# A change to a kernel

A Trainium2 kernel in raw Bass. Each change is traced through the code before it is run; then its result is given, and at the end why.

## The inputs

From the reference program:

~~~python
kernel_name = 'mk_decoder_preln_d2_seqx_r8_05be36'
~~~

The reference program's inputs, by name, type and shape:

~~~text
x: float32 [16, 64, 256]
ctx_1024: float32 [16, 64, 128]
mask_BxS2_bf1: bool [16, 64]
L0_attn_W_in: float32 [1280, 256]
L0_attn_W_dt: float32 [512, 128]
L0_attn_b_dt: float32 [512]
L0_attn_conv_w: float32 [512, 1, 4]
L0_attn_conv_b: float32 [512]
L0_attn_A_log: float32 [512, 16]
L0_attn_D_param: float32 [512]
L0_attn_W_out: float32 [256, 512]
L0_xattn_Wq: float32 [256, 2048]
L0_xattn_Wk: float32 [128, 2048]
L0_xattn_Wv: float32 [128, 2048]
L0_xattn_Wo: float32 [2048, 256]
L0_xattn_gq: float32 [128]
L0_xattn_gk: float32 [128]
L0_ffn_w_router: float32 [2, 256]
L0_ffn_w_fc: float32 [2, 1024, 256]
L0_ffn_w_proj: float32 [2, 256, 1024]
L1_attn_Wqkv: float32 [768, 256]
L1_attn_b_qkv: float32 [768]
L1_attn_Wout: float32 [256, 256]
L1_attn_b_out: float32 [256]
L1_xattn_Wq: float32 [256, 2048]
L1_xattn_Wk: float32 [128, 1024]
L1_xattn_Wv: float32 [128, 1024]
L1_xattn_Wo: float32 [2048, 256]
L1_ffn_w_gate: float32 [1024, 256]
L1_ffn_w_up: float32 [1024, 256]
L1_ffn_w_down: float32 [256, 1024]
~~~

## The kernel

This version passes the check below. Parts that the changes do not touch are left out, as marked.

~~~python
from contextlib import ExitStack
import concourse.bass as bass
from concourse import mybir
F32 = mybir.dt.float32
BF16 = mybir.dt.bfloat16
U8 = mybir.dt.uint8
ALU = mybir.AluOpType
ACT = mybir.ActivationFunctionType
AX = mybir.AxisListType
B, S, D = 16, 64, 256
TOK = B * S
NT = TOK // 128
KH = D // 128
HALF = TOK // 2
# ... lines 15 to 17 left out
CD, HD, NH = 128, 128, 16
# ... lines 19 to 26 left out
QSCALE = float(HD) ** -0.5
# ... lines 28 to 30 left out
        self.sem, self.n = sem, 0
# ... lines 32 to 35 left out
def work_turns(order):
    seen, turns = {"act": 0, "dve": 0}, {}
    for w, (job, by) in enumerate(order):
        seen[by] += 1
        turns[job] = (w, by, seen[by])
    return turns
def program(nc, io, out):
    ctx = ExitStack()
    with ctx:
        def sb(name, shape, dt=F32):
            return ctx.enter_context(nc.sbuf_tensor(name, shape, dt))
        sems = {}
        def sem(name):
            if name not in sems:
                sems[name] = ctx.enter_context(nc.semaphore(name))
            return sems[name]
        ident = sb("ident", [128, 128])
# ... lines 53 to 57 left out
        xn = sb("xn", [128, NT, D])
        xnT = sb("xnT", [128, KH, TOK])
        ctxT = sb("ctxT", [128, TOK])
        ctxn = sb("ctxn", [128, NT, CD])
# ... lines 62 to 68 stand in the diff
        qkb = sb("qkb", [128, 4])
        ps = ctx.enter_context(nc.psum_tensor("ps", [128, 8, 512], F32))
        region = {"A": sb("region_a", [128, 48 * 256]), "B": sb("region_b", [128, 48 * 256]),
                  "C": sb("region_c", [128, 64 * 256])}
        def view(name, kb, shape, dt=F32, rows=128):
            size = 4 if dt == F32 else 2 if dt == BF16 else 1
            n = 1
            for d in shape:
                n *= d
            a = int(kb * 256)
            words = n * size // 4
            v = region[name][0:rows, a:a + words]
            if dt != F32:
                v = v.bitcast(dt)
            if len(shape) == 2:
                v = v.rearrange("p (a b) -> p a b", b=shape[1])
            if len(shape) == 3:
                v = v.rearrange("p (a b c) -> p a b c", b=shape[1], c=shape[2])
# ... lines 87 to 93 stand in the diff
        m_wout = view("B", 16, [NK, D])
        m_sb = view("B", 20, [2, TOK], BF16, 96)
        m_sc = view("B", 24, [4, TOK], BF16, 96)
        m_part = [view("B", 32 + 2 * i, [TOK], BF16) for i in range(3)]
# ... lines 98 to 108 left out
        wq = view("A", 0, [KH, NH * HD])
        wk = view("A", 16, [NH * HD])
# ... lines 111 to 115 left out
        wo1 = view("A", 24, [NH, D])
        wvo = view("C", 0, [NH, D])
# ... lines 118 to 140 stand in the diff
        a_bv = view("A", 44, [D])
        a_bo = view("A", 45, [D])
        a_q = view("C", 0, [KH, TOK])
        a_k = view("C", 8, [KH, TOK])
        a_v = view("C", 16, [NT, D])
# ... lines 146 to 151 stand in the diff
        t_up_q = t_wq[1].rearrange("p (k n) -> p k n", k=KH)
        t_down_q = t_wq[2].rearrange("p (k n) -> p k n", k=HB)
# ... lines 154 to 161 left out
        def tiles2(a):
            return ps[:, a, :].rearrange("p (t n) -> p t n", t=2)
        def pair(a):
            return ps[:, a:a + 2, :].rearrange("p a n -> p (a n)")
        def spread(col8):
            return col8.unsqueeze(2).to_broadcast([128, NT, S])
        def head_order(layer):
# ... lines 169 to 193 stand in the diff
                              (a_log, "a_log"), (mpar, "mpar"), (head_mask, "head_mask")):
                load(dst[:], io[name], "ld_const")
            load(small[:, 3:5], io["g"], "ld_const")
            load(qkb[:, :], io["a_bqk"], "ld_const")
# ... lines 198 to 205 left out
            for k in range(-1, NK):
                sp.wait_ge(sem("m_parts"), k + 2)
                if k < 0:
# ... lines 209 to 211 left out
                    sp.wait_ge(sem("ld_sb"), 96)
                else:
                    if k > 0:
                        sp.wait_ge(sem("m_c"), DST * k)
# ... lines 216 to 239 stand in the diff
            sp.wait_ge(sem("st_out"), 16 * NT)
        @block.gpsimd
        def _(pool):
            step = Counted(sem("pool_step"))
            for h in range(NH):
# ... lines 245 to 247 left out
                pool.tensor_scalar(a_qm[h % 2], a_q[:, h // 8, :], head_mask[:, h % 8:h % 8 + 1], None,
                                   ALU.mult).then_inc(sem("a_qm"), 1)
            pool.wait_ge(sem("t_ws"), 1)
            for i in range(3):
# ... lines 252 to 255 left out
                pool.tensor_scalar(t_wq[i], t_w[i], MAGIC, None, ALU.subtract).then_inc(sem("t_wq"), 1)
        @block.scalar
        def _(act):
            step = Counted(sem("act_step"))
            def after(ins):
# ... lines 261 to 269 stand in the diff
                        act.activation(xnT[:, :, 256 * g:256 * g + 256], tiles2(g), ACT.Copy)\
                            .then_inc(sem("ln_T"), 1)
# ... lines 272 to 274 left out
            act.wait_ge(sem("ready"), 1)
            norm_rows(0)
            act.wait_ge(sem("ld_const"), 160)
            act.activation(a_log[:, :, :], a_log[:, :, :], ACT.Exp).then_inc(sem("m_aexp"), 1)
            def split(bank, rows):
                p0, p1 = m_part[0][0:rows], m_part[1][0:rows]
                act.activation(p0, pair(bank)[0:rows], ACT.Copy).then_inc(sem("m_p0"), 1)
            for k in range(NK):
                base = 6 + 4 * (k - 1) if k else 0
                if k == 0:
                    act.wait_ge(sem("m_proj"), 1)
                    act.activation(m_dtl, pair(0), ACT.Copy).then_inc(sem("m_dtl"), 1)
# ... lines 287 to 289 left out
                    act.activation(m_part[1][0:64], m_rest[0:64], ACT.Copy).then_inc(sem("m_p1"), 1)
# ... lines 291 to 305 left out
                act.activation(m_dbu[0], pair(4), ACT.Identity, bias=mpar[:, k, 7:8]).then_inc(sem("m_dtx"), 1)
                after(act.activation(m_dbu[1], pair(4), ACT.Abs, bias=mpar[:, k, 7:8]))
                after(act.activation(m_hc[0], m_dbu[1], ACT.Exp, scale=-1.0))
                act.activation(m_hc[1], m_hc[0], ACT.Ln, bias=one_col).then_inc(sem("m_ln"), 1)
                act.wait_ge(sem("m_delta"), k + 1)
                for n in range(DST):
# ... lines 312 to 314 left out
                    act.activation(m_da[n % 2][:, :, 1:S], m_delta[:, :, 1:S], ACT.Exp,
                                   scale=a_log[:, k, n:n + 1]).then_inc(sem("m_da"), 1)
            def cross(layer):
                turns, tag = TURNS[layer], f"x{layer}"
                filled, freed = sem(tag + "_filled"), sem(tag + "_free_act")
                def bank(job):
                    w = turns[job][0]
                    act.wait_ge(filled, w + 1)
                    return ps[:, 6 + w % 2, :]
                if layer == 1:
                    for i in range(NH // 2):
                        b = bank(("wqk", i, 0))
                        act.activation(wqk[:, 2 * i:2 * i + 2].rearrange("p a b c -> p (a b c)"), b,
# ... lines 328 to 370 stand in the diff
            norm_rows(2)
            act.wait_ge(sem("f_ld"), 1)
            act.activation(small[:, 24:32], small[:, 16:24], ACT.Exp, scale=-1.0).then_inc(sem("f_e"), 1)
            for n in range(4 * HB):
# ... lines 375 to 377 left out
                act.activation(f_act[n % 4], f_leaky[n % 2], ACT.Square).then_inc(sem("f_act"), 1)
            norm_rows(3)
            for n in range(8):
                act.wait_ge(sem("a_proj"), n + 1)
                dst = (a_q if n < 4 else a_k)[:, n // 2 % 2, HALF * (n % 2):HALF * (n % 2) + HALF]
                act.activation(dst, ps[:, 4 + n % 4, :], ACT.Identity, bias=qkb[:, n // 2:n // 2 + 1])\
                    .then_inc(sem("a_qk"), 1)
# ... lines 385 to 394 stand in the diff
                act.activation(a_oT[:, :, 256 * g:256 * g + 256], tiles2(4 + g), ACT.Copy)\
                    .then_inc(sem("a_oT"), 1)
            norm_rows(4)
# ... lines 398 to 417 left out
        def _(pe):
            def norm_rows(ln):
                for g in range(4):
                    pe.wait_ge(sem("ln_xn"), 8 * ln + 2 * g + 2)
                    for k in range(KH):
                        for a in range(2):
                            last = pe.transpose(tiles2(g)[:, k, 128 * a:128 * a + 128],
                                                xn[:, 2 * g + a, 128 * k:128 * k + 128], ident[:, :])
                    last.then_inc(sem("ln_tr"), 1)
                pe.wait_ge(sem("ln_T"), 4 * ln + 4)
# ... lines 428 to 492 left out
                last.then_inc(sem("m_out"), 1)
            def cross(layer):
                turns, tag = TURNS[layer], f"x{layer}"
                by_turn = {w: (by, n) for w, by, n in turns.values()}
                pe.wait_ge(sem("ld_" + tag), 96 if layer == 0 else 64)
                def bank(job):
                    w = turns[job][0]
                    if w >= 2:
                        by, n = by_turn[w - 2]
                        pe.wait_ge(sem(f"{tag}_free_{by}"), n)
                    return ps[:, 6 + w % 2, :]
                filled = sem(tag + "_filled")
                wv_h, wo_h = (wvT, wo) if layer == 0 else (wvT1, wo1)
                for i in range(NH // 2):
# ... lines 507 to 511 left out
                    last.then_inc(filled, 1)
                if layer == 1:
                    for i in range(NH // 2):
                        b = bank(("wqk", i, 0))
                        for a in range(2):
                            for k in range(KH):
                                c = (2 * a + k) * 128
# ... lines 519 to 601 stand in the diff
            norm_rows(2)
            pe.wait_ge(sem("ld_f"), 48)
# ... lines 604 to 651 left out
            for i in range(NH + 3):
                if i < NH:
                    pe.wait_ge(sem("a_qm"), i + 1)
                    pe.wait_ge(sem("a_qk"), 8)
                    if i >= 2:
                        pe.wait_ge(sem("a_t"), i - 1)
# ... lines 658 to 663 left out
                if i >= 3:
                    h = i - 3
                    pe.wait_ge(sem("a_pT"), h + 1)
                    pe.wait_ge(sem("a_v"), 4)
                    for r in range(2):
                        for j in range(4):
# ... lines 670 to 676 stand in the diff
                if 2 <= i < NH + 2:
                    h = i - 2
                    pe.wait_ge(sem("a_p"), h + 1)
                    if h >= 1:
# ... lines 681 to 687 stand in the diff
                pe.wait_ge(sem("a_o"), 4)
                for k in range(KH):
# ... lines 690 to 693 left out
            for t in range(NT):
# ... lines 695 to 698 left out
                last.then_inc(sem("a_out"), 1)
            norm_rows(4)
            pe.wait_ge(sem("t_abs"), 3)
            pe.matmul(ps[:, 4, 0:3], ones[:, :], small[:, 8:11], start=True, stop=True).then_inc(sem("t_sum"), 1)
# ... lines 703 to 740 left out
        def _(dve):
            step = Counted(sem("dve_step"))
# ... lines 743 to 764 stand in the diff
            dve.wait_ge(sem("ld_const"), 160)
            dve.tensor_scalar(mpar[:, :, 7:8], mpar[:, :, 6:7], 2.0, None, ALU.mult).then_inc(sem("m_b2"), 1)
# ... lines 767 to 776 left out
            for k in range(NK):
# ... lines 778 to 788 left out
                for lag in range(1, DCONV):
                    ins = dve.scalar_tensor_tensor(out=acc[:, :, lag:], in0=raw[:, :, :S - lag],
# ... lines 791 to 808 left out
                for n in range(DST):
                    u = DST * k + n
                    dve.wait_ge(sem("m_b"), u + 1)
                    dve.tensor_tensor(m_dbu[n % 2], pair(2 * (n % 2)), m_du, ALU.mult).then_inc(sem("m_dbu"), 1)
                    dve.wait_ge(sem("m_dbu"), u + 1)
                    dve.wait_ge(sem("m_da"), u + 1)
                    dve.tensor_tensor_scan(m_h[n % 2], m_da[n % 2].rearrange("p b t -> p (b t)"), m_dbu[n % 2], 0.0,
                                           ALU.mult, ALU.add).then_inc(sem("m_scan"), 1)
# ... lines 817 to 820 left out
                    dve.tensor_tensor(m_hc[n % 2], pair(4), m_h[n % 2], ALU.mult).then_inc(sem("m_hc"), 1)
                dve.wait_ge(sem("m_y"), DST * (k + 1))
                dve.scalar_tensor_tensor(out=m_yg[:, k, :], in0=m_u, scalar=mpar[:, k, 5:6], in1=pair(6),
                                         op0=ALU.mult, op1=ALU.add).then_inc(sem("m_yd"), 1)
# ... lines 825 to 837 stand in the diff
                def bank(job):
                    w = turns[job][0]
                    dve.wait_ge(filled, w + 1)
                    return ps[:, 6 + w % 2, :]
# ... lines 842 to 892 stand in the diff
            dve.wait_ge(sem("f_logit"), 1)
            after(dve.tensor_copy(dlt, lg[:, :, 0]))
            dve.tensor_tensor(dlt, dlt, lg[:, :, 1], ALU.subtract).then_inc(sem("f_diff"), 1)
# ... lines 896 to 904 left out
            for n in range(4 * HB):
# ... lines 906 to 910 left out
                dve.tensor_tensor(f_leaky[n % 2], h, f_neg[n % 2], ALU.add).then_inc(sem("f_leaky"), 1)
                for m in ([n - 3] if n % HB == 3 and n > 3 else []) + ([n] if n == 4 * HB - 1 else []):
# ... lines 913 to 915 left out
                    for t in range(4):
                        tt = 4 * c + t
                        ins = dve.scalar_tensor_tensor(out=x[:, tt, :], in0=tiles2(2 * e + t // 2)[:, t % 2, :],
                                                       scalar=w_e[e][:, tt:tt + 1], in1=x[:, tt, :],
                                                       op0=ALU.mult, op1=ALU.add)
# ... lines 921 to 928 stand in the diff
                dve.wait_ge(sem("a_vproj"), j + 1)
                dve.tensor_tensor(a_v[:, 2 * j:2 * j + 2, :], tiles2(j),
                                  a_bv.unsqueeze(1).to_broadcast([128, 2, D]), ALU.add).then_inc(sem("a_v"), 1)
            for t in range(NT):
                ins = dve.tensor_tensor(x[:, t, :], x[:, t, :], a_bo, ALU.add)
            after(ins)
            tops = [small[:, 56:64], small[:, 64:72]]
# ... lines 936 to 948 stand in the diff
                                         op0=ALU.mult, op1=ALU.add).then_inc(sem("a_t"), 1)
                dve.wait_ge(sem("a_t"), h + 1)
                after(dve.tensor_reduce(tops[h % 2], t, AX.X, ALU.max))
                if h >= 2:
                    dve.wait_ge(sem("a_tr"), h - 1)
                dve.tensor_tensor(t, t, spread(tops[h % 2]), ALU.subtract).then_inc(sem("a_shift"), 1)
# ... lines 955 to 957 left out
            for g in range(4):
                r, j0 = g // 2, 2 * (g % 2)
# ... lines 960 to 968 stand in the diff
                    .then_inc(sem("t_abs"), 1)
            ws, iws = small[:, 16:19], small[:, 19:22]
# ... lines 971 to 982 stand in the diff
            after(dve.tensor_reduce(xs, xn[:, :, :], AX.X, ALU.max, apply_absolute_value=True))
            after(dve.tensor_scalar(xs, xs, 1.0 / 127.0, EPS, ALU.mult, ALU.add))
            after(dve.reciprocal(xrs, xs))
            for t in range(NT):
                ins = dve.tensor_scalar(t_xr[:, t, :], xn[:, t, :], xrs[:, t:t + 1], 127.0, ALU.mult, ALU.min)
            after(ins)
            after(dve.tensor_scalar(t_xr, t_xr, -128.0, MAGIC, ALU.max, ALU.add))
            dve.tensor_scalar(t_xq, t_xr, MAGIC, None, ALU.subtract).then_inc(sem("t_xq"), 1)
            after(dve.tensor_scalar(g_sc, xs, ws[:, 0:1], None, ALU.mult))
            dve.tensor_scalar(u_sc, xs, ws[:, 1:2], None, ALU.mult).then_inc(sem("t_sc"), 1)
            dve.wait_ge(sem("t_sc"), 1)
            hs, hr, dn = small[:, 72:80], small[:, 80:88], small[:, 88:96]
            for t in range(NT + 1):
                if t < NT:
                    h = t_h[t % 2]
                    dve.wait_ge(sem("t_gate"), t + 1)
                    dve.scalar_tensor_tensor(out=h, in0=pair(2), scalar=u_sc[:, t:t + 1], in1=t_gate[t % 2],
                                             op0=ALU.mult, op1=ALU.mult).then_inc(sem("t_prod"), 1)
# ... lines 1001 to 1016 left out
def layouts(i):
# ... lines 1018 to 1034 left out
    ctxn = ctx.reshape(4, 2, 2, S, CD).transpose(1, 3, 0, 2, 4).reshape(128, NT, CD)
# ... lines 1036 to 1070 left out
def kernel(**inputs):
# ... lines 1072 to 1075 left out
    arrays, io = {}, {}
    for name, a in layouts({k: np.asarray(v) for k, v in inputs.items()}).items():
        arrays[f"in_{name}"] = a
        io[name] = nc.dram_tensor(f"in_{name}", a.shape, mybir.dt.from_np(a.dtype), kind="ExternalInput").ap()
# ... lines 1080 to 1083 left out
~~~

## The check

Each version is built for the chip and then run in the instruction-level simulator with its race detector on. The run must end, and the outputs must be finite and agree with the reference within bounds. A version can fail by a data race, a semaphore race, a deadlock, NaN or inf, wrong values, a read of memory that it has not written, or a refusal by the build. The simulator fills memory that was never written with NaN and refuses most reads of bytes that still belong to an earlier tile.

## Change 1, to the kernel above

~~~diff
--- before.py
+++ after.py
@@ -62,7 +62,7 @@
         stats = sb("stats", [128, NT, 6])
         mv = sb("mv", [128, NT, 2])
         rstd = sb("rstd", [128, NT])
-        small = sb("small", [128, 96])
+        small = sb("small", [128, 160])
         head_mask = sb("head_mask", [128, 8])
         a_log = sb("a_log", [128, NK, DST])
         mpar = sb("mpar", [128, NK, 8])
@@ -87,7 +87,6 @@
             return v
         eps_col = small[:, 0:1]
         one_col = small[:, 1:2]
-        zero_col = small[:, 2:3]
         gq_col, gk_col, g_col = small[:, 3:4], small[:, 4:5], small[:, 5:6]
         m_win = view("B", 0, [KH, M_COLS])
         m_wdt = view("B", 14, [DI])
@@ -118,23 +117,23 @@
         k_gain = view("C", 16, [TOK])
         k_sq = view("C", 20, [TOK])
         k_rn = view("C", 24, [TOK])
-        k_T = view("C", 28, [TOK])
+        k_T = [view("C", 28 + 4 * i, [TOK]) for i in range(2)]
+        q_sq = view("C", 36, [TOK])
         wqk = view("C", 16, [NH, KH, CD])
-        q_T = view("C", 32, [TOK])
-        q_sq = view("C", 36, [TOK])
-        sm_t = [view("C", 40 + 4 * i, [NT, S]) for i in range(2)]
-        sm_e = [view("C", 42 + 4 * i, [NT, S]) for i in range(2)]
-        p_T = view("C", 48, [4, 128])
-        o_T = view("C", 50, [TOK])
-        mask_add = view("C", 54, [NT, S])
-        mask_f = view("C", 56, [NT, S])
-        mask_u8 = view("C", 58, [NT, S], U8)
+        mask_add = view("C", 32, [B, S])
+        mask_f = view("C", 36, [B, S])
+        q_T = view("C", 40, [2 * TOK])
+        sm_t = view("C", 48, [B, S])
+        sm_e = view("C", 52, [B, S])
+        mask_u8 = view("C", 52, [B, S], U8)
+        o_T = view("C", 56, [2, TOK])
+        p_T = view("B", 44, [2, 512])
         f_fc = view("B", 0, [KH, 2 * HID])
         f_proj = view("B", 16, [2 * HB, D])
         f_neg = [view("C", 2 * i, [HALF]) for i in range(2)]
         f_leaky = [view("C", 4 + 2 * i, [HALF]) for i in range(2)]
         f_act = [view("C", 8 + 2 * i, [HALF]) for i in range(4)]
-        f_router = view("C", 60, [KH, 2])
+        f_router = view("B", 40, [KH, 2])
         a_wqkv = view("B", 32, [KH, 3 * D])
         a_wout = view("B", 38, [KH, D])
         a_bias = view("A", 40, [NH, S])
@@ -146,6 +145,9 @@
         a_qm = [view("C", 24 + 4 * i, [TOK]) for i in range(2)]
         a_o = view("C", 0, [NT, D])
         a_oT = view("C", 8, [KH, TOK])
+        a_t = [view("C", 40 + 4 * i, [NT, S]) for i in range(2)]
+        a_e = [view("C", 42 + 4 * i, [NT, S]) for i in range(2)]
+        a_pT = view("C", 48, [4, 128])
         t_w = [view("B", 8 * i, [2048]) for i in range(3)]
         t_wq = [view("B", kb, [2048], BF16) for kb in (24, 28, 40)]
         t_gate_q = t_wq[0].rearrange("p (k n) -> p k n", k=KH)
@@ -169,25 +171,26 @@
             order = [(("wvo", i, 0), "dve") for i in range(NH // 2)]
             if layer == 1:
                 order += [(("wqk", i, 0), "act") for i in range(NH // 2)]
-            for i in range(NH + 2):
-                if i < NH:
-                    order += [(("q", i, c), "act") for c in range(2)]
-                    if layer == 0:
-                        order += [(("k", i, c), "act") for c in range(2)]
-                        order += [(("ss", i, c), "act") for c in range(2)]
-                        order += [(("qn", i, 0), "act")]
-                if 1 <= i <= NH:
-                    order += [(("o", i - 1, r), "dve") for r in range(2)]
+            for i in range(NH // 2 + 1):
+                if i < NH // 2:
+                    for a in range(2):
+                        order += [(("q", 2 * i + a, c), "act") for c in range(2)]
+                        if layer == 0:
+                            order += [(("k", 2 * i + a, c), "act") for c in range(2)]
+                            order += [(("ss", 2 * i + a, c), "act") for c in range(2)]
+                            order += [(("qn", 2 * i + a, 0), "act")]
+                if i >= 1:
+                    order += [(("pT", i - 1, a), "dve") for a in range(2)]
+                    order += [(("o", i - 1, n), "act") for n in range(4)]
             return order
         TURNS = [work_turns(head_order(0)), work_turns(head_order(1))]
-        NTURNS = [len(t) for t in TURNS]
         block = ctx.enter_context(nc.Block())
         @block.sync
         def _(sp):
             def load(dst, src, name):
                 sp.dma_start(dst, src).then_inc(sem(name), 16)
-            for t in range(NT):
-                load(x[:, t, :], io["x"][:, t, :], "ld_x")
+            for g in range(4):
+                load(x[:, 2 * g:2 * g + 2, :], io["x"][:, 2 * g:2 * g + 2, :], f"ld_rows{g}")
             for k in range(KH):
                 load(m_win[:, k, :], io["m_win"][:, k, :], "ld_m")
             for dst, name in ((ident, "ident"), (ones, "ones"), (identb, "identb"), (sel_c, "sel_c"), (sel_b, "sel_b"),
@@ -216,24 +219,22 @@
                     for part in range(3):
                         for a in range(4):
                             load(m_sc[32 * part:32 * part + 32, a, :], m_part[part][32 * a:32 * a + 32, :], "ld_sc")
-            sp.wait_ge(sem("x_done"), 1)
+            sp.wait_ge(sem("ln_xn"), 2 * NT)
             for name, dst in (("f_router", f_router), ("f_fc", f_fc), ("f_proj", f_proj)):
                 load(dst, io[name], "ld_f")
             load(a_wqkv, io["a_wqkv"], "ld_a")
             load(a_wout, io["a_wout"], "ld_a")
-            sp.wait_ge(sem("x_done"), 2)
+            sp.wait_ge(sem("ln_xn"), 3 * NT)
             load(a_bias, io["a_bias"], "ld_a")
             load(a_bv, io["a_bv"].partition_broadcast(128), "ld_a")
             load(a_bo, io["a_bo"].partition_broadcast(128), "ld_a")
             for name, dst in (("x1_wvT", wvT1), ("x1_wo", wo1), ("x1_wqT", wqT1), ("x1_wkT", wkT1)):
                 load(dst, io[name], "ld_x1")
-            sp.wait_ge(sem("x_done"), 3)
+            sp.wait_ge(sem("ln_xn"), 4 * NT)
             for i, name in enumerate(("t_gate", "t_up", "t_down")):
                 load(t_w[i], io[name], "ld_t")
-            sp.wait_ge(sem("x_done"), 4)
-            for s in range(2):
-                m = io["mask"].rearrange("(p s) k -> s p k", s=2)[s]
-                load(mask_u8[64 * s:64 * s + 64, :, :], m.partition_broadcast(64), "ld_x1m")
+            sp.wait_ge(sem("ln_xn"), 5 * NT)
+            load(mask_u8, io["mask"].partition_broadcast(128), "ld_x1m")
             for t in range(NT):
                 sp.wait_ge(sem("y_done"), t + 1)
                 sp.dma_start(out[:, t, :], x[:, t, :]).then_inc(sem("st_out"), 16)
@@ -261,9 +262,11 @@
                 step.on(ins)
                 act.wait_ge(step.sem, step.n)
             def norm_rows(ln, transposed=True):
-                act.wait_ge(sem("ln_var"), ln + 1)
-                after(act.activation(rstd[:, :], mv[:, :, 1], ACT.Ln, bias=eps_col))
-                act.activation(rstd[:, :], rstd[:, :], ACT.Exp, scale=-0.5).then_inc(sem("ln_rstd"), 1)
+                for g in range(4):
+                    act.wait_ge(sem("ln_var"), 4 * ln + g + 1)
+                    r = rstd[:, 2 * g:2 * g + 2]
+                    after(act.activation(r, mv[:, 2 * g:2 * g + 2, 1], ACT.Ln, bias=eps_col))
+                    act.activation(r, r, ACT.Exp, scale=-0.5).then_inc(sem("ln_rstd"), 1)
                 if transposed:
                     for g in range(4):
                         act.wait_ge(sem("ln_tr"), 4 * ln + g + 1)
@@ -328,43 +331,57 @@
                                        ACT.Copy).then_inc(freed, 1)
                 def exps(i):
                     act.wait_ge(sem(tag + "_shift"), i + 1)
-                    act.activation(sm_e[0], sm_t[0], ACT.Exp).then_inc(sem(tag + "_exp"), 1)
-                for i in range(NH + 1):
-                    if i < NH:
-                        for c in range(2):
-                            cs = slice(c * HALF, c * HALF + HALF)
-                            b = bank(("q", i, c))
-                            if layer == 0:
-                                act.activation(q_sq[:, cs], b, ACT.Square)
-                            act.activation(q_T[:, cs], b, ACT.Copy).then_inc(freed, 1)
-                            if c == 0 and i >= 1:
-                                exps(i - 1)
-                    else:
-                        exps(i - 1)
-                    if i < NH and layer == 0:
-                        for c in range(2):
-                            cs = slice(c * HALF, c * HALF + HALF)
-                            b = bank(("k", i, c))
-                            act.activation(k_sq[:, cs], b, ACT.Square)
-                            act.activation(k_gain[:, cs], b, ACT.Copy, scale=g_col).then_inc(freed, 1)
+                    act.activation(sm_e, sm_t, ACT.Exp).then_inc(sem(tag + "_exp"), 1)
+                def queries(h):
+                    for c in range(2):
+                        b = bank(("q", h, c))
+                        if layer == 0:
+                            act.activation(q_sq[:, c * HALF:c * HALF + HALF], b, ACT.Square)
+                            a = h % 2 * TOK + c * HALF
+                            act.activation(q_T[:, a:a + HALF], b, ACT.Copy).then_inc(freed, 1)
+                        else:
+                            dst = q_T.rearrange("p (b a q) -> p b a q", a=2, q=S)[:, 8 * c:8 * c + 8, h % 2, :]
+                            act.activation(dst, b.rearrange("p (b q) -> p b q", q=S), ACT.Copy).then_inc(freed, 1)
+                def keys(h):
+                    if h >= 1:
+                        act.wait_ge(sem("x0_kT"), 2 * h)
+                    for c in range(2):
+                        cs = slice(c * HALF, c * HALF + HALF)
+                        b = bank(("k", h, c))
+                        act.activation(k_sq[:, cs], b, ACT.Square)
+                        act.activation(k_gain[:, cs], b, ACT.Copy, scale=g_col).then_inc(freed, 1)
+                def norms(h):
+                    for c in range(2):
+                        cs = slice(c * HALF, c * HALF + HALF)
+                        b = bank(("ss", h, c))
+                        act.activation(k_rn[:, cs], b, ACT.Ln, scale=1.0 / HD, bias=eps_col).then_inc(freed, 1)
+                        act.wait_ge(freed, turns[("ss", h, c)][2])
+                        act.activation(k_rn[:, cs], k_rn[:, cs], ACT.Exp, scale=-0.5).then_inc(sem("x0_rk"), 1)
+                    b = bank(("qn", h, 0))
+                    lnq = small[:, 96 + 8 * (h % 2):104 + 8 * (h % 2)]
+                    act.activation(lnq, b[:, 0:8], ACT.Ln, scale=1.0 / HD, bias=eps_col).then_inc(freed, 1)
+                    act.wait_ge(freed, turns[("qn", h, 0)][2])
+                    if h >= 2:
+                        act.wait_ge(sem("x0_t"), h // 2)
+                    act.activation(small[:, 112 + 8 * (h % 2):120 + 8 * (h % 2)], lnq, ACT.Exp, scale=-0.5)\
+                        .then_inc(sem("x0_rq"), 1)
+                for i in range(NH // 2 + 1):
+                    for a in range(2):
+                        h = 2 * i + a
+                        if h < NH:
+                            queries(h)
+                        if i >= 1 and a == 0:
+                            exps(i - 1)
+                        if h < NH and layer == 0:
+                            keys(h)
+                            norms(h)
                     if i >= 1:
-                        act.wait_ge(sem(tag + "_tr"), i)
-                        act.activation(p_T, ps[:, 5, :].rearrange("p (a b) -> p a b", a=4), ACT.Copy)\
-                            .then_inc(sem(tag + "_pT"), 1)
-                    if i < NH and layer == 0:
-                        for c in range(2):
-                            cs = slice(c * HALF, c * HALF + HALF)
-                            b = bank(("ss", i, c))
-                            act.activation(k_rn[:, cs], b, ACT.Ln, scale=1.0 / HD, bias=eps_col).then_inc(freed, 1)
-                            act.wait_ge(freed, turns[("ss", i, c)][2])
-                            act.activation(k_rn[:, cs], k_rn[:, cs], ACT.Exp, scale=-0.5)\
-                                .then_inc(sem("x0_rk"), 1)
-                        b = bank(("qn", i, 0))
-                        act.activation(small[:, 40:48], b[:, 0:8], ACT.Ln, scale=1.0 / HD, bias=eps_col)\
-                            .then_inc(freed, 1)
-                        act.wait_ge(freed, turns[("qn", i, 0)][2])
-                        act.activation(small[:, 48:56], small[:, 40:48], ACT.Exp, scale=-0.5)\
-                            .then_inc(sem("x0_rq"), 1)
+                        for n in range(4):
+                            b = bank(("o", i - 1, n))
+                            r, jh = n % 2, n // 2
+                            dst = o_T.rearrange("p a (j r n) -> p r a j n", r=2, n=128)[:, r, :, 2 * jh:2 * jh + 2]
+                            act.activation(dst, b.rearrange("p (a j n) -> p a j n", a=2, j=2), ACT.Copy)\
+                                .then_inc(freed, 1)
             norm_rows(1)
             act.wait_ge(sem("x0_g"), 1)
             cross(0)
@@ -385,10 +402,10 @@
             for i in range(NH + 2):
                 if i < NH:
                     act.wait_ge(sem("a_shift"), i + 1)
-                    act.activation(sm_e[i % 2], sm_t[i % 2], ACT.Exp).then_inc(sem("a_exp"), 1)
+                    act.activation(a_e[i % 2], a_t[i % 2], ACT.Exp).then_inc(sem("a_exp"), 1)
                 if i >= 2:
                     act.wait_ge(sem("a_tr"), i - 1)
-                    act.activation(p_T, ps[:, 5, :].rearrange("p (a b) -> p a b", a=4), ACT.Copy)\
+                    act.activation(a_pT, ps[:, 5, :].rearrange("p (a b) -> p a b", a=4), ACT.Copy)\
                         .then_inc(sem("a_pT"), 1)
             for g in range(4):
                 act.wait_ge(sem("a_otr"), g + 1)
@@ -519,83 +536,98 @@
                                 last = pe.matmul(b[:, c:c + 128], wqT1[:, 2 * i + a, 128 * k:128 * k + 128],
                                                  wkT1[:, i, :], start=True, stop=True)
                         last.then_inc(filled, 1)
-                def queries(i):
+                def queries(h):
                     for c in range(2):
-                        b = bank(("q", i, c))
+                        b = bank(("q", h, c))
                         for k in range(KH):
-                            w = wq[:, k, HD * i:HD * i + HD] if layer == 0 else wqk[:, i, k, :]
+                            w = wq[:, k, HD * h:HD * h + HD] if layer == 0 else wqk[:, h, k, :]
                             last = pe.matmul(b, w, xnT[:, k, c * HALF:c * HALF + HALF],
                                              start=(k == 0), stop=(k == KH - 1))
                         last.then_inc(filled, 1)
-                def keys(i):
+                def keys(h):
                     for c in range(2):
-                        b = bank(("k", i, c))
-                        pe.matmul(b, wk[:, HD * i:HD * i + HD], ctxT[:, c * HALF:c * HALF + HALF],
+                        b = bank(("k", h, c))
+                        pe.matmul(b, wk[:, HD * h:HD * h + HD], ctxT[:, c * HALF:c * HALF + HALF],
                                   start=True, stop=True).then_inc(filled, 1)
-                def norms(i):
+                def norms(h):
                     for c in range(2):
-                        b = bank(("ss", i, c))
-                        pe.wait_ge(sem("x0_free_act"), turns[("k", i, c)][2])
+                        b = bank(("ss", h, c))
+                        pe.wait_ge(sem("x0_free_act"), turns[("k", h, c)][2])
                         pe.matmul(b, ones[:, :], k_sq[:, c * HALF:c * HALF + HALF],
                                   start=True, stop=True).then_inc(filled, 1)
-                    b = bank(("qn", i, 0))
+                    b = bank(("qn", h, 0))
                     for t in range(NT):
                         last = pe.matmul(b[:, t:t + 1], q_sq[:, 128 * t:128 * t + 128], ones[:, 0:1],
                                          start=True, stop=True)
                     last.then_inc(filled, 1)
                 def scores(i):
-                    pe.wait_ge(sem(tag + "_free_act"), turns[("q", i, 1)][2])
-                    if layer == 0:
-                        pe.wait_ge(sem("x0_kT"), 2 * i + 2)
+                    pe.wait_ge(sem(tag + "_free_act"), turns[("q", 2 * i + 1, 1)][2])
                     if i >= 1:
                         pe.wait_ge(sem(tag + "_t"), i)
-                    kk = k_T if layer == 0 else ctxT
-                    for b in range(B):
-                        last = pe.matmul(ps[64 * (b % 2):64 * (b % 2) + 64, 4, S * (b // 2):S * (b // 2) + S],
-                                         q_T[:, S * b:S * b + S], kk[:, S * b:S * b + S], start=True, stop=True)
+                    if layer == 0:
+                        for a in range(2):
+                            pe.wait_ge(sem("x0_kT"), 2 * (2 * i + a) + 2)
+                            for b in range(B):
+                                q = a * TOK + S * b
+                                last = pe.matmul(ps[64 * (b % 2):64 * (b % 2) + 64, 4 + a,
+                                                    S * (b // 2):S * (b // 2) + S],
+                                                 q_T[:, q:q + S], k_T[a][:, S * b:S * b + S], start=True, stop=True)
+                    else:
+                        for b in range(B):
+                            j, r, s = b // 4, b // 2 % 2, b % 2
+                            c = S * (4 * j + 2 * s + r)
+                            last = pe.matmul(pair(4)[:, c:c + S], q_T[:, 128 * b:128 * b + 128],
+                                             ctxT[:, S * b:S * b + S], start=True, stop=True)
                     last.then_inc(sem(tag + "_s"), 1)
                 def turn_probs(i):
                     pe.wait_ge(sem(tag + "_p"), i + 1)
-                    if i >= 1:
-                        pe.wait_ge(sem(tag + "_pT"), i)
-                    for j in range(4):
-                        last = pe.transpose(ps[:, 5, 128 * j:128 * j + 128],
-                                            sm_t[1][:, 2 * j:2 * j + 2, :].rearrange("p a b -> p (a b)"), ident[:, :])
-                    last.then_inc(sem(tag + "_tr"), 1)
+                    for a in range(2):
+                        b = bank(("pT", i, a))
+                        for m in range(4):
+                            c = 8 * a + 2 * m
+                            last = pe.transpose(b[:, 128 * m:128 * m + 128],
+                                                sm_t[:, c:c + 2, :].rearrange("p a b -> p (a b)"), ident[:, :])
+                        last.then_inc(filled, 1)
                 def context(i):
-                    pe.wait_ge(sem(tag + "_pT"), i + 1)
-                    for r in range(2):
-                        b = bank(("o", i, r))
-                        for j in range(4):
-                            for s in range(2):
-                                c = (2 * j + s) * S
-                                last = pe.matmul(b[:, c:c + S], ctxn[64 * r:64 * r + 64, 2 * j + s, :],
-                                                 p_T[64 * r:64 * r + 64, j, 64 * s:64 * s + 64],
-                                                 start=True, stop=True)
+                    pe.wait_ge(sem(tag + "_free_dve"), turns[("pT", i, 1)][2])
+                    for n in range(4):
+                        b = bank(("o", i, n)).rearrange("p (a m q) -> p a m q", a=2, m=4)
+                        r, jh = n % 2, n // 2
+                        for m in range(4):
+                            js = 4 * jh + m
+                            if layer == 0:
+                                mov = p_T[64 * r:64 * r + 64, :, S * js:S * js + S]
+                            else:
+                                mov = p_T.rearrange("p c (m a q) -> p (c m) a q", a=2, q=S)[64 * r:64 * r + 64, js]
+                            last = pe.matmul(b[:, :, m, :], ctxn[64 * r:64 * r + 64, js, :], mov,
+                                             start=True, stop=True)
                         last.then_inc(filled, 1)
                 def project_out(i):
-                    pe.wait_ge(sem(tag + "_free_dve"), turns[("o", i, 1)][2])
                     for t in range(NT):
-                        last = pe.matmul(tiles2(t // 2)[:, t % 2, :], o_T[:, 128 * t:128 * t + 128], wvo[:, i, :],
-                                         start=(i == 0 and t % 2 == 0), stop=(i == NH - 1),
-                                         skip_group_check=True)
-                    last.then_inc(sem(tag + "_out"), 1)
-                for i in range(NH + 2):
-                    if i < NH:
-                        queries(i)
-                        if layer == 0:
-                            keys(i)
-                    if i >= 2:
-                        project_out(i - 2)
-                    if 1 <= i <= NH:
+                        if t % 2 == 0:
+                            pe.wait_ge(sem(tag + "_free_act"), turns[("o", i, 3)][2])
+                        for a in range(2):
+                            last = pe.matmul(tiles2(t // 2)[:, t % 2, :], o_T[:, a, 128 * t:128 * t + 128],
+                                             wvo[:, 2 * i + a, :], start=(i == 0 and a == 0 and t % 2 == 0),
+                                             stop=(i == NH // 2 - 1 and a == 1), skip_group_check=True)
+                        if t % 2 and i == NH // 2 - 1:
+                            last.then_inc(sem(tag + "_out"), 1)
+                for i in range(NH // 2 + 2):
+                    for a in range(2):
+                        h = 2 * i + a
+                        if h < NH:
+                            queries(h)
+                            if layer == 0:
+                                keys(h)
+                        if a == 1 and i >= 2:
+                            project_out(i - 2)
+                        if h < NH and layer == 0:
+                            norms(h)
+                    if 1 <= i <= NH // 2:
                         turn_probs(i - 1)
-                    if i < NH and layer == 0:
-                        norms(i)
-                    if 1 <= i <= NH and layer == 0:
-                        context(i - 1)
-                    if i < NH:
+                    if i < NH // 2:
                         scores(i)
-                    if 1 <= i <= NH and layer == 1:
+                    if 1 <= i <= NH // 2:
                         context(i - 1)
             norm_rows(1)
             cross(0)
@@ -670,7 +702,7 @@
                             for s in range(2):
                                 last = pe.matmul(ps[64 * s:64 * s + 64, 2 * r + j // 2,
                                                     256 * (j % 2) + HDS * h:256 * (j % 2) + HDS * h + HDS],
-                                                 p_T[64 * r:64 * r + 64, j, 64 * s:64 * s + 64],
+                                                 a_pT[64 * r:64 * r + 64, j, 64 * s:64 * s + 64],
                                                  a_v[64 * r:64 * r + 64, 2 * j + s, HDS * h:HDS * h + HDS],
                                                  start=True, stop=True)
                     last.then_inc(sem("a_ctx"), 1)
@@ -681,7 +713,7 @@
                         pe.wait_ge(sem("a_pT"), h)
                     for j in range(4):
                         last = pe.transpose(ps[:, 5, 128 * j:128 * j + 128],
-                                            sm_e[h % 2][:, 2 * j:2 * j + 2, :].rearrange("p a b -> p (a b)"),
+                                            a_e[h % 2][:, 2 * j:2 * j + 2, :].rearrange("p a b -> p (a b)"),
                                             ident[:, :])
                     last.then_inc(sem("a_tr"), 1)
             for g in range(4):
@@ -743,22 +775,30 @@
             def after(ins):
                 step.on(ins)
                 dve.wait_ge(step.sem, step.n)
-            def norm_rows(ln):
-                for t in range(NT):
+            def norm_rows(ln, ready=None):
+                def scale(g):
+                    dve.wait_ge(sem("ln_rstd"), 4 * ln + g + 1)
+                    for t in (2 * g, 2 * g + 1):
+                        dve.tensor_scalar(xn[:, t, :], x[:, t, :], mv[:, t, 0:1], rstd[:, t:t + 1],
+                                          ALU.subtract, ALU.mult).then_inc(sem("ln_xn"), 1)
+                for g in range(4):
                     if ln == 0:
-                        dve.wait_ge(sem("ld_x"), 16 * NT)
-                    last = dve.bn_stats(stats[:, t, :], x[:, t, :])
-                after(last)
-                for t in range(NT):
-                    last = dve.bn_aggr(mv[:, t, :], stats[:, t, :])
-                last.then_inc(sem("ln_var"), 1)
-                dve.wait_ge(sem("ln_rstd"), ln + 1)
-                for t in range(NT):
-                    dve.tensor_scalar(xn[:, t, :], x[:, t, :], mv[:, t, 0:1], rstd[:, t:t + 1],
-                                      ALU.subtract, ALU.mult).then_inc(sem("ln_xn"), 1)
+                        dve.wait_ge(sem(f"ld_rows{g}"), 16)
+                    if ready is not None:
+                        dve.wait_ge(ready[0], ready[1][g])
+                        after(dve.tensor_tensor(x[:, 2 * g:2 * g + 2, :], tiles2(g), x[:, 2 * g:2 * g + 2, :],
+                                                ALU.add))
+                    for t in (2 * g, 2 * g + 1):
+                        last = dve.bn_stats(stats[:, t, :], x[:, t, :])
+                    after(last)
+                    for t in (2 * g, 2 * g + 1):
+                        last = dve.bn_aggr(mv[:, t, :], stats[:, t, :])
+                    last.then_inc(sem("ln_var"), 1)
+                    if g >= 1:
+                        scale(g - 1)
+                scale(3)
             dve.memset(eps_col, EPS)
-            dve.memset(one_col, 1.0)
-            dve.memset(zero_col, 0.0).then_inc(sem("ready"), 1)
+            dve.memset(one_col, 1.0).then_inc(sem("ready"), 1)
             norm_rows(0)
             for i in range(2):
                 after(dve.memset(m_da[i][:, :, 0:1], 0.0))
@@ -825,13 +865,6 @@
                 dve.wait_ge(sem("m_yd"), k + 1)
                 dve.wait_ge(sem("m_zs"), k + 1)
                 dve.tensor_tensor(m_yg[:, k, :], m_yg[:, k, :], m_zs, ALU.mult).then_inc(sem("m_yg"), 1)
-            def add_tiles(ready):
-                for g in range(4):
-                    dve.wait_ge(ready[0], ready[1][g])
-                    ins = dve.tensor_tensor(x[:, 2 * g:2 * g + 2, :], tiles2(g), x[:, 2 * g:2 * g + 2, :], ALU.add)
-                ins.then_inc(sem("x_done"), 1)
-            add_tiles((sem("m_out"), [2, 4, 6, 8]))
-            dve.wait_ge(sem("x_done"), 1)
             def cross(layer):
                 turns, tag = TURNS[layer], f"x{layer}"
                 filled, freed = sem(tag + "_filled"), sem(tag + "_free_dve")
@@ -842,51 +875,50 @@
                 for i in range(NH // 2):
                     b = bank(("wvo", i, 0))
                     dve.tensor_copy(wvo[:, 2 * i:2 * i + 2, :], b.rearrange("p (a n) -> p a n", a=2)).then_inc(freed, 1)
-                top, den = small[:, 64:72], small[:, 72:80]
+                top, den = small[:, 128:144], small[:, 144:160]
+                def over_keys(col16):
+                    return col16.unsqueeze(2).to_broadcast([128, B, S])
                 def shift(i):
-                    s = ps[:, 4, :].rearrange("p (a b) -> p a b", b=S)
+                    s = pair(4).rearrange("p (a b) -> p a b", b=S)
                     dve.wait_ge(sem(tag + "_s"), i + 1)
                     if layer == 0:
-                        dve.wait_ge(sem("x0_rq"), i + 1)
-                        ins = dve.tensor_tensor(sm_t[0], s, spread(small[:, 48:56]), ALU.mult)
+                        dve.wait_ge(sem("x0_rq"), 2 * i + 2)
+                        ins = dve.tensor_tensor(sm_t, s, over_keys(small[:, 112:128]), ALU.mult)
                     else:
-                        ins = dve.scalar_tensor_tensor(out=sm_t[0], in0=s, scalar=QSCALE, in1=mask_add,
+                        ins = dve.scalar_tensor_tensor(out=sm_t, in0=s, scalar=QSCALE, in1=mask_add,
                                                        op0=ALU.mult, op1=ALU.add)
                     ins.then_inc(sem(tag + "_t"), 1)
                     dve.wait_ge(sem(tag + "_t"), i + 1)
-                    after(dve.tensor_reduce(top, sm_t[0], AX.X, ALU.max))
-                    dve.tensor_tensor(sm_t[0], sm_t[0], spread(top), ALU.subtract).then_inc(sem(tag + "_shift"), 1)
+                    after(dve.tensor_reduce(top, sm_t, AX.X, ALU.max))
+                    dve.tensor_tensor(sm_t, sm_t, over_keys(top), ALU.subtract).then_inc(sem(tag + "_shift"), 1)
                 def divide(i):
                     dve.wait_ge(sem(tag + "_exp"), i + 1)
                     if layer == 1:
-                        after(dve.tensor_tensor(sm_e[0], sm_e[0], mask_f, ALU.mult))
-                    after(dve.tensor_reduce(den, sm_e[0], AX.X, ALU.add))
+                        after(dve.tensor_tensor(sm_e, sm_e, mask_f, ALU.mult))
+                    after(dve.tensor_reduce(den, sm_e, AX.X, ALU.add))
                     if layer == 1:
                         after(dve.tensor_scalar(den, den, 1e-30, None, ALU.max))
                     after(dve.reciprocal(den, den))
-                    dve.tensor_tensor(sm_t[1], sm_e[0], spread(den), ALU.mult).then_inc(sem(tag + "_p"), 1)
-                for i in range(NH + 1):
+                    dve.tensor_tensor(sm_t, sm_e, over_keys(den), ALU.mult).then_inc(sem(tag + "_p"), 1)
+                for i in range(NH // 2 + 1):
                     if i >= 1:
                         shift(i - 1)
                         divide(i - 1)
-                    if i < NH and layer == 0:
-                        for c in range(2):
-                            cs = slice(c * HALF, c * HALF + HALF)
-                            dve.wait_ge(sem("x0_rk"), 2 * i + c + 1)
-                            dve.tensor_tensor(k_T[:, cs], k_gain[:, cs], k_rn[:, cs], ALU.mult)\
-                                .then_inc(sem("x0_kT"), 1)
+                    if i < NH // 2 and layer == 0:
+                        for a in range(2):
+                            for c in range(2):
+                                cs = slice(c * HALF, c * HALF + HALF)
+                                dve.wait_ge(sem("x0_rk"), 2 * (2 * i + a) + c + 1)
+                                dve.tensor_tensor(k_T[a][:, cs], k_gain[:, cs], k_rn[:, cs], ALU.mult)\
+                                    .then_inc(sem("x0_kT"), 1)
                     if i >= 1:
-                        for r in range(2):
-                            b = bank(("o", i - 1, r))
-                            dst = o_T.rearrange("p (j r n) -> p r j n", r=2, n=128)[:, r]
-                            dve.tensor_copy(dst, b.rearrange("p (j n) -> p j n", n=128)).then_inc(freed, 1)
-                add_tiles((sem(tag + "_out"), [NH] * 4))
-            norm_rows(1)
+                        for a in range(2):
+                            dve.tensor_copy(p_T[:, a, :], bank(("pT", i - 1, a))).then_inc(freed, 1)
+            norm_rows(1, (sem("m_out"), [2, 4, 6, 8]))
             after(dve.tensor_tensor(g_col, gq_col, gk_col, ALU.mult))
             dve.tensor_scalar(g_col, g_col, QSCALE, None, ALU.mult).then_inc(sem("x0_g"), 1)
             cross(0)
-            dve.wait_ge(sem("x_done"), 2)
-            norm_rows(2)
+            norm_rows(2, (sem("x0_out"), [1, 2, 3, 4]))
             lg = ps[:, 7, 0:2 * NT].rearrange("p (t e) -> p t e", e=2)
             dlt, mag, pick = small[:, 8:16], small[:, 16:24], small[:, 32:40]
             w_e = [small[:, 80:88], small[:, 88:96]]
@@ -921,8 +953,6 @@
                         if t == 3:
                             ins.then_inc(sem("f_x"), 1)
                             dve.wait_ge(sem("f_x"), done)
-            after(dve.memset(small[:, 72:80], 0.0))
-            dve.tensor_copy(small[:, 72:80], small[:, 80:88]).then_inc(sem("x_done"), 1)
             norm_rows(3)
             dve.wait_ge(sem("ld_a"), 80)
             for j in range(4):
@@ -936,13 +966,13 @@
             dens2 = [small[:, 72:80], small[:, 80:88]]
             def a_divide(h):
                 dve.wait_ge(sem("a_exp"), h + 1)
-                e, dens = sm_e[h % 2], dens2[h % 2]
+                e, dens = a_e[h % 2], dens2[h % 2]
                 after(dve.tensor_reduce(dens, e, AX.X, ALU.add))
                 after(dve.reciprocal(dens, dens))
                 dve.tensor_tensor(e, e, spread(dens), ALU.mult).then_inc(sem("a_p"), 1)
             for h in range(NH):
                 s = ps[:, 4 + 2 * (h % 2), :].rearrange("p (a b) -> p a b", b=S)
-                t = sm_t[h % 2]
+                t = a_t[h % 2]
                 dve.wait_ge(sem("a_s"), h + 1)
                 dve.scalar_tensor_tensor(out=t, in0=s, scalar=float(HDS) ** -0.5,
                                          in1=a_bias[:, h, :].unsqueeze(1).to_broadcast([128, NT, S]),
@@ -960,9 +990,7 @@
                 dve.wait_ge(sem("a_ctx"), NH)
                 dve.tensor_copy(a_o.rearrange("p (j r) n -> p r j n", r=2)[:, r, j0:j0 + 2, :], tiles2(g))\
                     .then_inc(sem("a_o"), 1)
-            add_tiles((sem("a_out"), [2, 4, 6, 8]))
-            dve.wait_ge(sem("x_done"), 4)
-            norm_rows(4)
+            norm_rows(4, (sem("a_out"), [2, 4, 6, 8]))
             dve.wait_ge(sem("ld_t"), 48)
             for i in range(3):
                 dve.tensor_reduce(small[:, 8 + i:9 + i], t_w[i], AX.X, ALU.add, apply_absolute_value=True)\
@@ -971,12 +999,14 @@
             dve.wait_ge(sem("t_sum"), 1)
             after(dve.tensor_scalar(ws, ps[:, 4, 0:3], 1.0 / (HID * D), EPS, ALU.mult, ALU.add))
             dve.reciprocal(iws, ws).then_inc(sem("t_ws"), 1)
-            dve.wait_ge(sem("ld_x1m"), 32)
-            after(dve.tensor_copy(mask_f, mask_u8))
+            dve.wait_ge(sem("ld_x1m"), 16)
+            for s in range(2):
+                last = dve.tensor_copy(mask_f.rearrange("p (j s r) k -> p s j r k", s=2, r=2)[:, s],
+                                       mask_u8.rearrange("p (j r s) k -> p s j r k", s=2, r=2)[:, s])
+            after(last)
             after(dve.tensor_scalar(mask_add, mask_f, 1.0, -NEG, ALU.subtract, ALU.mult))
             cross(1)
-            dve.wait_ge(sem("x_done"), 5)
-            norm_rows(5)
+            norm_rows(5, (sem("x1_out"), [1, 2, 3, 4]))
             dve.wait_ge(sem("ln_xn"), 48)
             xs, xrs = small[:, 24:32], small[:, 32:40]
             g_sc, u_sc = small[:, 56:64], small[:, 64:72]
~~~

### Trace

**Step 1. Hunks in order.**
- `small` grows from 96 to 160 columns (256 bytes per partition). `zero_col` goes.
- Region C views: `k_T` ×2 at 28 and 32, `q_sq` 36, `mask_add` 32, `mask_f` 36, `q_T` 40–48, `sm_t` 48–52, `sm_e` 52–56, `mask_u8` 52, `o_T` 56–64. `p_T` goes to B 44–48 and `f_router` to B 40. `a_t`, `a_e`, `a_pT` are new at C 40–50.
- `head_order` now runs over head pairs, with jobs `pT` (dve) and `o` (act, four). `NTURNS` goes.
- sync: four `ld_rows{g}` loads; `x_done` waits become `ln_xn` waits; one mask DMA.
- scalar: `norm_rows` per group; cross restructured.
- tensor: cross restructured; `x*_out` counts to 4.
- vector: residual add folded into `norm_rows`; cross on [128,16,64]; mask permuted.

**Step 2. Space and overlap.** `[B,S]` fp32 is 1024 words, 4 KB; `q_T` and `o_T` are 8 KB, `p_T` is 4 KB. In layer 0, C holds 16, 20, 24, 28, 32, 36, 40, 48, 52, 56 without overlap. In layer 1, `wqk` fills 16–32, then the masks fill 32–40. Only `mask_u8` lies under `sm_e`. Its readers are the two mask copies, closed by `after(last)` before `cross(1)`, while `sm_e` is first written after `x1_shift` reaches 1. In B, `a_wout` is 38–40, `f_router` starts at 40, and `t_wq[2]` is 40–44. `p_T` at 44 meets none of the printed cross-time or FFN views. The unseen Mamba views in B are finished when `m_out` reaches 8.

**Step 3. Do the loads start too early?** `ln_xn` at 16 means `norm_rows(1)` has finished, and that waited on `m_out` 2, 4, 6, 8. 24 comes after `x0_out` 4, 32 after the last `f_x`, and 40 after `a_out` 8. Each is later than the removed `x_done` value. The mask has 16×64 bytes, one DMA, matched by `wait_ge(sem("ld_x1m"), 16)`.

**Step 4. norm_rows.** For ln=1, g=0: add and `after`, two `bn_stats` and `after`, two `bn_aggr`, `ln_var` 5. ScalarE waits for 4+0+1=5 and increments `ln_rstd` to 5. `scale(0)` waits for 5 and runs after group 1's statistics. The last, `scale(3)`, waits for 8; `ln_xn` reaches 16. Can a transpose overwrite bank g before its add? PE waits for `8*ln+2g+2`, produced after that add on VectorE. For ln=3 there is no `ready`, but the printed `dve.wait_ge(sem("f_x"), done)` ends the last write of `x`. The removed memset and copy touched only `small[72:88]` and carried no needed wait. ScalarE rewrites an `rstd` group only after the next norm's `ln_var`, later than the old `scale`.

**Step 5. Turn order, layer 0.** The list is eight `wvo`; then per i, q q k k ss ss qn for each of two heads, then pT pT o o o o of i−1. PE issues `queries`, `keys`, `norms` twice, `turn_probs(i-1)`, `scores(i)`, `context(i-1)`: the same sequence, as the other two take no turn. ScalarE takes q, k, ss, qn, then o; VectorE takes wvo, then pT. At i=8 there are only pT and o of pair 7. PE's i=8 runs `project_out(6)`, and i=9 runs `project_out(7)`.

**Step 6. Deadlock?** i=0: `keys(1)` on ScalarE waits for `x0_kT` 2, from VectorE after `x0_rk` 2, from `norms(0)`. `scores(0)` waits for `x0_kT` 4. i=1: VectorE `shift(0)` needs `x0_s` 1 and `x0_rq` 2; `divide(0)` needs `exps(0)`, which ScalarE issues after `queries(2)` and before `keys(2)`. `keys(2)` waits for 4, already there. `norms(2)` waits for `x0_t` 1, from `shift(0)`. `keys(3)` waits for 6, from VectorE after `divide(0)`. PE's `turn_probs(0)` waits for `x0_p` 1, and `scores(1)` for `x0_kT` 8, which VectorE issues before its pT copies. The middle trip i=4 has the same shape with `x0_kT` 16, 18, 20. At i=8 no key waits remain. No cycle appears. Layer 1 drops the key waits.

**Step 7. Single buffers.** `q_T` of the next pair is written after its q `filled`, which PE signals after `scores(i)`; the Trainium skill says matmuls complete in program order. `k_T[a]` is rewritten after `shift(i-1)` waited for `_s`. `k_gain` is guarded by `x0_kT` 2h. `p_T` is rewritten after pT's `filled`, later than the old `context`. `o_T` is rewritten after o's `filled`, later than `project_out(i-2)`. `sm_t` is rewritten by `shift` after the preceding pT copies. `small[112:128]` is guarded by `x0_t` h//2. Each has a counting wait.

**Step 8. PSUM.** Scores use banks 4 and 5, guarded by `_t`; jobs alternate 6 and 7, guarded by w−2. Layer 1's `t_sum` in bank 4 is read before VectorE's first `wvo` free, which PE waits on at w=2. In `project_out`, t=0, a=0 starts bank 0; t=1, a=0 has start false with cleared bits and overwrites, as the skill's PSUM page describes; a=1 then adds. `x*_out` increments on t=1, 3, 5, 7, fitting `[1,2,3,4]`; later PE writes are in other banks.

**Step 9. Indices, layer 0.** With b=4j+2r+s, scores land at partition 64s+q, slot 8a+2j+r. The transpose gives row 64r+k, column 128j+64s+q, so js=2j+s, matching `ctxn` from `transpose(1, 3, 0, 2, 4)`. The output with j=2jh+m//2 lands in `o_T` at 256j+128r+64s+q=64b+q. `small[112+8a+t]` matches slot 8a+b//2.

**Step 10. Indices, layer 1.** `q_T` is (b,a,q); slot is 4j+2s+r, largest column 960+64=1024, each block within one bank. The mask copy maps (j r s) to (j s r), the same slot. The transpose of slots 8c+2m, +1 gives js=4c+m, matched by `p c (m a q) -> p (c m) a q`. The matmul's moving and output shapes are both [.,2,64].

**Step 11. Legality and names.** ScalarE and VectorE read PSUM and write SBUF fp32; patterns have at most three free dims. Each VectorE op has at most one PSUM tensor. The row-tile halves r=0 and r=1 write different banks. Whether an omitted line still uses `zero_col`, `NTURNS`, `x_done` or `ld_x` is not shown.

**Step 12. Forecast.** No printed line yields a fault. The riskiest new access is the single `sm_t`, reused for scores and probabilities. It is closed by `_exp` before `divide` writes it and by `bank(("pT", i - 1, a))` before the next `shift`. The change should pass; the remaining doubt lies in builder limits on the 3-D matmul operands and in unseen lines.

Verdict before the run: it passes the check (chance of passing: 86 in 100).

### Result

The version passed the check.

## Why change 1 passed

A near version failed with a data race:

~~~text
RaceCondition: Single-core race (core 0)
WRITE(region_c) without proper synchronization with prior op WRITE(region_c) that updates ld_f to 16, but this WRITE only waited on ld_f >= 0. The prior op is SDMA packets on HWDGE queue of SP (qSPDynamicHW) engines 0,1,2,3,4,5,6,7,8,9,10,11,12,13,14,15 (#78 on engine 0).
Prior Instruction I-140 :  SP DMACopy wait:S[ln_xn]>=16 out=[dt.float32@region_c_set+15360:[[16384, 128], [1, 4]]] in=[dt.float32@in_f_router_set:[[4, 128], [1, 4]]] queue=qSPDynamicHW mode=Copy oob_is_err=True cce_op=AluOpType.bypass single_packet=False ant_dge_precooked=True  update:S[ld_f]+=16
[cut]
~~~

From that version to this one:

~~~diff
--- before.py
+++ after.py
@@ -134,5 +134,5 @@
         f_leaky = [view("C", 4 + 2 * i, [HALF]) for i in range(2)]
         f_act = [view("C", 8 + 2 * i, [HALF]) for i in range(4)]
-        f_router = view("C", 60, [KH, 2])
+        f_router = view("B", 40, [KH, 2])
         a_wqkv = view("B", 32, [KH, 3 * D])
         a_wout = view("B", 38, [KH, D])
~~~

The easiest place to break is the router-weight load, which overlaps `cross(0)` in time. Sync issues the `ld_f` loads after `sp.wait_ge(sem("ln_xn"), 2 * NT)`, that is 16, reached at the end of `norm_rows(1)`. PE's printed wait, `pe.wait_ge(sem("ld_f"), 48)`, comes only after `cross(0)`. Anything loaded there must therefore miss every buffer of `cross(0)`.

The change grows `o_T` to `view("C", 56, [2, TOK])`: 2048 words, C 56 to 64. `f_router = view("B", 40, [KH, 2])` keeps the load clear of it: 4 words at B 40, above `a_wout` (38 to 40) and below `p_T` (44 to 48). `t_wq[2]` also begins at B 40, but is written much later, after `t_ws`.

The near version left `f_router` at C 60. Its message names the DMA from `in_f_router` to `region_c+15360`, which is 60 × 256, issued on `ln_xn>=16`. A later write to `region_c` had waited only for `ld_f >= 0`. The second instruction is cut; it is likely ScalarE's copy into `o_T`. Before the change `o_T` was C 50 to 54 and the mask views ended by 59, so C 60 was free. The rule, that a later write to the bytes that an SP DMA writes needs an ordering wait, comes from the message.

The trace in hindsight. The forecast was right. Step 2 came nearest to the deciding fact: it separates `f_router` at B 40 from `a_wout` and from `p_T` at 44. It never asked what C 60 would have met, and step 3 compared the early loads with the removed `x_done` values, not with the buffers `cross(0)` writes meanwhile. Step 12 called `sm_t` the riskiest access; its closure by `_exp` holds, but the near version broke elsewhere. Step 2 rested partly on unseen Mamba views, and step 11 left open unseen uses of `zero_col`, `NTURNS`, `x_done` and `ld_x`; the pass settles these for the build and simulator, along with the doubt in step 12 about 3-D matmul operands. Behaviour on a chip: not run.

To carry over. When a scratch buffer grows or moves inside a shared region, list the prefetch DMAs issued before that phase whose completion is awaited only after it, and check their destination ranges against the buffer's new range.
